# A change to a kernel

A Trainium2 kernel in raw Bass. Each change is traced through the code before it is run; then its result is given, and at the end why.

## The inputs

From the reference program:

~~~python
kernel_name = 'mk_gps_d1_gnn_r16_30f205'
~~~

The reference program's inputs, by name, type and shape:

~~~text
x: float32 [6250, 256]
src: int32 [100000]
dst: int32 [100000]
edge_weight: float32 [100000]
L0_gnn_Ws: float32 [4, 256, 64]
L0_gnn_bs: float32 [4, 64]
L0_gnn_aw: float32 [4, 129]
L0_gnn_ab: float32 [4]
L0_mix_Wq: float32 [4, 256, 256]
L0_mix_Wk: float32 [4, 256, 256]
L0_mix_Wv: float32 [4, 256, 256]
L0_mix_Wo: float32 [4, 256, 256]
L0_mix_bo: float32 [4, 256]
L0_mix_ln1_g: float32 [4, 256]
L0_mix_ln1_b: float32 [4, 256]
L0_mix_W1: float32 [4, 256, 1024]
L0_mix_b1: float32 [4, 1024]
L0_mix_W2: float32 [4, 1024, 256]
L0_mix_b2: float32 [4, 256]
L0_mix_ln2_g: float32 [4, 256]
L0_mix_ln2_b: float32 [4, 256]
L0_ffn_W_fx: float32 [256, 512]
L0_ffn_b_fx: float32 [512]
L0_ffn_W_x: float32 [256, 512]
L0_ffn_b_x: float32 [512]
L0_ffn_W_slice: float32 [64, 64]
L0_ffn_b_slice: float32 [64]
L0_ffn_W_q: float32 [64, 64]
L0_ffn_W_k: float32 [64, 64]
L0_ffn_W_v: float32 [64, 64]
L0_ffn_W_out: float32 [512, 256]
L0_ffn_b_out: float32 [256]
L0_ffn_temperature: float32 [1, 8, 1, 1]
~~~

## The kernel

This version passes the check below. Parts that the changes do not touch are left out, as marked.

~~~python
import numpy as np
import concourse.bass as bass
from concourse import mybir
from contextlib import ExitStack
F32, BF16, I32 = mybir.dt.float32, mybir.dt.bfloat16, mybir.dt.int32
ALU, ACT, AX = mybir.AluOpType, mybir.ActivationFunctionType, mybir.AxisListType
P = 128
def build_program(nc, x, src, dst, edge_weight, Ws, bs, aw, ab, Wq, Wk, Wv, Wo, bo, ln1_g, ln1_b, W1, b1, W2, b2,
                  ln2_g, ln2_b, W_fx, b_fx, W_x, b_x, W_slice, b_slice, W_q, W_k, W_v, W_out, b_out,
                  temperature, out):
    N, D = x.shape
    NE = src.shape[0]
    HG, _, DG = Ws.shape
    DEPTH, FF = b1.shape
    HM = 8
    DH = D // HM
    HF = temperature.shape[1]
    DF = W_slice.shape[0]
    G = W_slice.shape[1]
    SL = HF * G
    PAIRS = HF // 2
    R = 125
    NT = N // R
    assert NT * R == N and DF == 64 and G == 64 and DH == 32 and D == 256 and FF == 1024
    GT = 4
    groups = [(t, min(GT, NT - t)) for t in range(0, NT, GT)]
    NGR = len(groups)
    KC = D // P
    FB = FF // P
    QKV = 3 * D
    SCALE_MIX = float(DH) ** -0.25
    SCALE_FFN = float(DF) ** -0.5
    LAST = DEPTH - 1
    tiles = lambda s: groups[s][1]
    cols_of = lambda s: groups[s][1] * R
    pairs = lambda s: groups[s][1] // 2
    ER = 125
    EC = NE // ER
    assert ER * EC == NE
    HALF = -(-EC // 2)
    TE = 4
    TH = TE // 2
    BLK, HB = TE * P, TH * P
    NB = -(-((NE + NT * (HB - 1)) // HB) // 2)
    NH = 2 * NB
    SLOTS = NB * TE
    ROW = HG * DG + HG
    WF = ROW + HG
    TJ = next(j for j in range(1, NH + 1) if NH % j == 0 and NH // j <= P)
    TP = NH // TJ
    RC = -(-SLOTS // P)
    COUNT_STEP = 4 + NT // 2 + 3
    HALF_STEPS = NT // 4 + 1
    SORT_STEPS = COUNT_STEP + 1 + 2 * HALF_STEPS
    stages = []
    def put(us, stage, *at):
        stages.append(((stage, *at), us))
    def feed_forward_up(l, s):
        put(1.05 * tiles(s) / GT, "h2_t", l, s)
        for f in range(FB):
            put(1.7 * tiles(s) / GT, "up", l, s, f)
    def feed_forward_down(l, s, i):
        for h in range(2):
            put(1.75, "down", l, s, i, h)
    def attend(l, s, i):
        put(1.8, "attend", l, s, i)
    def keys(l, s):
        put(1.05 * tiles(s) / GT, "h1_t", l, s)
        put(3.5 * tiles(s) / GT, "keys", l, s)
    def queries(l, s):
        for i in range(pairs(s)):
            put(1.8, "queries", l, s, i)
    def turn(stage, l, s):
        put(1.05 * tiles(s) / GT, stage, l, s)
    def context(l, s):
        put(3.7 * tiles(s) / GT, "context", l, s)
    now = lambda: sum(us for _, us in stages)
    END, PRE = NGR - 1, NGR - 2
    def last_groups(l):
        queries(l, PRE)
        context(l, PRE)
        keys(l, END)
        put(0.0, "q_norm", l, PRE)
        queries(l, END)
        turn("q_t", l, PRE)
        turn("ek_t", l, END)
        context(l, END)
        put(12.0, "finish", l)
        put(0.0, "q_norm", l, END)
        turn("q_t", l, END)
    for s in range(NGR):
        put(1.05, "x_t", s)
        if s >= 2:
            turn("ek_t", 0, s - 2)
        if s >= 1:
            put(1.05, "h1_t", 0, s - 1)
        if s >= 2:
            context(0, s - 2)
        if s >= 1:
            put(3.5, "keys", 0, s - 1)
        if s >= 2:
            turn("q_t", 0, s - 2)
        if 1 <= s <= PRE:
            queries(0, s - 1)
        put(1.15 * tiles(s), "feats", s)
        if 1 <= s <= PRE:
            put(0.0, "q_norm", 0, s - 1)
    mixed = now()
    turn("ek_t", 0, PRE)
    last_groups(0)
    for l in range(DEPTH):
        for s in range(2):
            for i in range(pairs(s)):
                attend(l, s, i)
            put(0.0, "ln2", l, s) if s == 0 else None
        feed_forward_up(l, 0)
        put(0.0, "ln2", l, 1)
        for s in range(1, NGR + 1):
            if 2 <= s < NGR:
                attend(l, s, 0)
                if l < LAST:
                    put(0.0, "q_norm", l + 1, s - 2)
                    turn("ek_t", l + 1, s - 2)
                for i in range(1, pairs(s)):
                    attend(l, s, i)
                put(0.0, "ln2", l, s)
                if l < LAST:
                    context(l + 1, s - 2)
            for i in range(tiles(s - 1)):
                feed_forward_down(l, s - 1, i)
                if i == 0 and 2 <= s < NGR and l < LAST:
                    turn("q_t", l + 1, s - 2)
                if i == 0 and s == NGR and l < LAST:
                    turn("ek_t", l + 1, PRE)
            put(0.0, "h1" if l < LAST else "total", *((l, s - 1) if l < LAST else (s - 1,)))
            if s < NGR:
                feed_forward_up(l, s)
                if l < LAST:
                    keys(l + 1, s - 1)
                    if s < END:
                        queries(l + 1, s - 1)
        if l < LAST:
            last_groups(l + 1)
    added = now()
    beside = []
    at = 20.0
    for k in range(SORT_STEPS):
        beside.append((at, ("sort", k)))
        at += 16.0 if at < mixed else 7.5
        if k == COUNT_STEP + HALF_STEPS:
            sorted_half = at
    edges_at = sorted_half + 1.45 * EC + 10.0
    beside.append((edges_at, ("edges",)))
    beside.append((edges_at + 25.0, ("rows",)))
    OTHERS_US = {"context": lambda l, s: 0.9, "keys": lambda l, s: 2.2 * tiles(s) / GT, "queries": lambda *a: 1.4,
                 "q_norm": lambda l, s: 3.0 * tiles(s) / GT, "attend": lambda *a: 0.7, "up": lambda *a: 0.5,
                 "ln2": lambda l, s: 4.5 * tiles(s) / GT, "down": lambda *a: 0.2, "finish": lambda l: 12.0,
                 "h1": lambda l, s: 4.5 * tiles(s) / GT, "total": lambda s: 1.2 * tiles(s) / GT}
    spare, most, at, room = [], 0.0, 0.0, 0.0
    for item, us in stages:
        inside = edges_at + 45.0 <= at <= added - 20.0
        spare.append(most if inside else None)
        at += us
        if inside:
            room += us - (OTHERS_US[item[0]](*item[1:]) if item[0] in OTHERS_US else 0.0)
            most = max(most, room)
    apart = most / (NB + 4)
    blocks = []
    for k in range(NB + 4):
        blocks.append((k * apart, ("edge", k)))
        if 2 <= k <= NB + 1:
            blocks.append(((k + 0.5) * apart, ("edge_exp", k)))
    beside.append((added - 6.0, ("join", 0)))
    order, at = [], 0.0
    for (item, us), free in zip(stages, spare):
        while blocks and free is not None and blocks[0][0] <= free:
            order.append(blocks.pop(0)[1])
        whole = item[0] != "down" or item[3:] == (0, 0) or item[3] % 2 == 0 and item[4] == 0
        while beside and beside[0][0] <= at and (whole or beside[0][1] != ("sort", COUNT_STEP)):
            if beside[0][1] == ("join", 0):
                order += [block for _, block in blocks]
                blocks = []
            order.append(beside.pop(0)[1])
        order.append(item)
        at += us
    order += [item for _, item in beside]
    for s in range(NGR + 1):
        if s < NGR:
            order.append(("slice_logits", s))
        if s + 1 < NGR:
            order.append(("join", s + 1))
        if s >= 1:
            order.append(("slice_sums", s - 1))
        if s < NGR:
            order.append(("slice_norm", s))
    order.append(("tokens",))
    for s in range(NGR):
        order.append(("output", s))
    A_FILLS = {"setup": lambda *a: 1 + PAIRS, "x_t": lambda *a: KC, "ek_t": lambda l, s: pairs(s), "q_t": lambda *a: KC,
               "h1_t": lambda *a: KC, "keys": lambda *a: KC, "feats": lambda s: tiles(s), "finish": lambda *a: KC + 1,
               "h2_t": lambda *a: KC, "up": lambda *a: 1, "rows": lambda: 2 * -(-RC // 4), "slice_logits": lambda *a: KC,
               "slice_sums": lambda *a: PAIRS, "tokens": lambda: PAIRS + 6 + PAIRS // 2}
    V_FILLS = {"setup": lambda *a: PAIRS, "context": lambda *a: 1, "queries": lambda *a: 1, "attend": lambda *a: 1,
               "down": lambda l, s, i, h: i % 2 * h, "finish": lambda *a: 1,
               "slice_logits": lambda s: tiles(s), "slice_sums": lambda *a: PAIRS // 2,
               "tokens": lambda: PAIRS + 1, "output": lambda s: pairs(s)}
    a_at, v_at, na, nv = {}, {}, 0, 0
    for item in [("setup",), *order]:
        a_at[item], v_at[item] = na, nv
        na += A_FILLS[item[0]](*item[1:]) if item[0] in A_FILLS else 0
        nv += V_FILLS[item[0]](*item[1:]) if item[0] in V_FILLS else 0
        nv += item == ("sort", COUNT_STEP)
    dram = lambda name, shape, dt=F32: nc.dram_tensor(name, shape, dt, kind="Internal").ap()
    table_d = dram("gather_table", (N, ROW))
# ... lines 215 to 218 left out
    x_d = [dram(f"residual{i}", (N, D)) for i in range(2)]
    q_d = dram("queries", (NGR, P, KC * GT * R))
    sw_d = dram("slice_weights", (NGR, P, PAIRS * GT * R))
    bias_d = dram("bias_parts", (3, 2 * DEPTH * D + D), BF16)
    wls_d = dram("slice_logit_weights", (P, KC * SL))
    ctx = ExitStack()
    with ctx:
        sb = lambda name, shape, dt=F32: ctx.enter_context(nc.sbuf_tensor(name, shape, dt))
        sem = lambda name: ctx.enter_context(nc.semaphore(name))
# ... lines 228 to 234 left out
        BFEAT, BSL, BO = 0, WF, WF + SL
        B2 = BO + DEPTH * D
        BOUT = B2 + DEPTH * D
        NBIAS = BOUT + D
        bias3 = sb("bias3", [3, NBIAS], BF16)
        cols = sb("cols", [P, P])
        NLN = DEPTH * KC
        NCOL = 4 * NLN + DEPTH * FB + PAIRS
# ... lines 243 to 245 left out
        W1_sb = sb("W1_sb", [P, KC * FF])
        W2_sb = sb("W2_sb", [P, FB * D])
        xs = [sb(f"xs{i}", [R, GT * D]) for i in range(3)]
        h1b = [sb(f"h1_{i}", [R, GT * D]) for i in range(2)]
# ... lines 250 to 256 left out
        qT_in = sb("qT_in", [P, KC * GT * R])
        gT = sb("gT", [P, FB * GT * R])
        ACC = max(NT * ROW, 13000)
        acc = sb("acc", [P, ACC])
        arena = sb("arena", [P, max(3 * SLOTS + 4 * TE * ROW + 4 * TE * R + 4 * BLK // 2, 8448 + PAIRS * GT * R)])
        as3 = sb("as3", [P, NT * 3 * HG], BF16)
        awe = sb("awe", [P, HG])
# ... lines 264 to 273 left out
        bank_a = [ctx.enter_context(nc.psum_tensor(f"bank_a{i}", [P, 512], F32)) for i in range(3)]
        bank_v = [ctx.enter_context(nc.psum_tensor(f"bank_v{i}", [P, 512], F32)) for i in range(3)]
        bank_e = [ctx.enter_context(nc.psum_tensor(f"bank_e{i}", [P, 512], F32)) for i in range(2)]
        ps_sum = [b[0:R, 0:ROW] for b in bank_e]
        ps_as = bank_e[0][:, 272:272 + TE * 3 * HG]
        NA, NV = len(bank_a), len(bank_v)
        col_ln = lambda kind, l, c: cols[:, kind * NLN + l * KC + c:kind * NLN + l * KC + c + 1]
        col_b1 = lambda l, f: cols[:, 4 * NLN + l * FB + f:4 * NLN + l * FB + f + 1]
        bias_rows = lambda at, n: bias3[:, at:at + n]
        bc = lambda ap, shape: ap.to_broadcast(shape)
# ... lines 284 to 296 left out
        KB = DEPTH * D // P
        NFLAT = 2 * KB + KC
# ... lines 299 to 316 left out
        SA = 0
        def carve(n, rows=ER):
            nonlocal SA
            SA += n
            return acc[0:rows, SA - n:SA]
# ... lines 322 to 370 left out
        NSW = len(sw_in)
# ... lines 372 to 374 left out
        UT = gT[:, 0:KC * SL].rearrange("p (c g) -> p c g", c=KC)
# ... lines 376 to 401 left out
        a_full, a_done, v_full, v_done = sem("a_full"), sem("a_done"), sem("v_full"), sem("v_done")
# ... lines 403 to 408 left out
        q_set, k_diff, k_bias, kh_set = sem("q_set"), sem("k_diff"), sem("k_bias"), sem("kh_set")
# ... lines 410 to 413 left out
        q_exp, k_alpha, w_relu, w_exp, sw_exp, lg_exp = (sem("q_exp"), sem("k_alpha"), sem("w_relu"), sem("w_exp"),
                                                         sem("sw_exp"), sem("lg_exp"))
        nth = lambda p, s: NGR * p + s + 1
# ... lines 417 to 424 left out
        queries_end = lambda l, s: v_end("queries", l, s, pairs(s) - 1)
        down_end = lambda l, s: v_end("down", l, s, tiles(s) - 1, 1)
# ... lines 427 to 441 left out
        def _(e):
            def load_x(p, s, source):
                slot, _ = x_loaded(p, s)
                if use(p, s) >= 3:
                    before = divmod(use(p, s) - 3, NGR)
                    if before[0] <= DEPTH:
                        e.wait_ge(*x_stored(*before))
                    else:
                        e.wait_ge(join_set, before[1] + 1)
                    if before[0] < DEPTH:
                        e.wait_ge(h1_set, nth(*before))
                e.dma_start(tiles_of(x_of(p, s), s), node_rows(source, s)).then_inc(slot, 16)
            def store_x(p, s, d):
                slot, _ = x_stored(p, s)
                e.dma_start(node_rows(d, s), tiles_of(x_of(p, s), s)).then_inc(slot, 16)
            def load_rows(d_sem, to, of, c):
                e.dma_start(to.rearrange("p (c n) -> p c n", c=c), of.rearrange("(c p) n -> p c n", p=P))\
                    .then_inc(d_sem, 16)
            def load_qkv(l):
                for j, a in enumerate((Wq, Wk, Wv)):
                    e.dma_start(weights(l)[:, :, j * D:(j + 1) * D], a[l].rearrange("(c p) n -> p c n", p=P))\
                        .then_inc(d_wqkv[l % 2], 16)
            def fetch_x(l, s):
                e.wait_ge(*x_stored(l, s))
                load_x(l + 1, s, x_d[l % 2])
            def load_xo(s):
                e.dma_start(tiles_of(xo, s), node_rows(x, s)).then_inc(d_xo, 16)
            def fetch_sw(s):
                n, k = cols_of(s), s % NSW
                if s < NSW:
                    e.wait_ge(d_sw, 16 * NGR)
                    e.wait_ge(v_done, v_end("slice_sums", NGR - 1))
                else:
                    e.wait_ge(v_done, v_end("output", s - NSW))
                e.dma_start(by_pair(sw_in[k])[:, :, 0:n], by_pair(sw_d[s])[:, :, 0:n]).then_inc(d_swin[k], 16)
# ... lines 477 to 509 left out
            for stage, *at in order:
# ... lines 511 to 529 left out
                elif stage == "q_t":
                    l, s = at
                    e.wait_ge(a_done, a_end("q_t", l, s))
                    if l:
                        e.wait_ge(*q_loaded(l - 1, s))
# ... lines 535 to 562 left out
                elif stage == "finish":
                    l, = at
                    if l == LAST:
                        e.wait_ge(a_done, a_end("finish", LAST))
                        e.wait_ge(d_wls, 16)
                        e.dma_start(wls, wls_d).then_inc(d_wls_in, 16)
                        load_xo(0)
                elif stage == "h2_t" and at[1] == 0:
                    l, _ = at
                    if l < LAST:
                        e.wait_ge(a_done, a_end("finish", l))
                        load_rows(d_wo, Wo_sb[:, :], Wo[l + 1], KC)
                        if l:
                            load_qkv(l + 1)
                elif stage == "down" and at[2:] == [0, 0]:
# ... lines 578 to 582 left out
                    if s == END and l < LAST:
                        e.wait_ge(a_done, a_end("up", l, NGR - 1, FB - 1))
                        load_rows(d_w1, W1_sb[:, :], W1[l + 1], KC)
                elif stage == "h1":
# ... lines 587 to 608 left out
                elif stage == "tokens":
                    e.wait_ge(a_done, a_end("up", LAST, NGR - 1, FB - 1))
                    load_rows(d_wfx, W1_sb[:, 0:KC * SL], W_fx, KC)
                    e.wait_ge(v_done, down_end(LAST, NGR - 1))
                    load_rows(d_wout, W2_sb[:, 0:PAIRS * D], W_out, PAIRS)
                    e.dma_start(bfx, b_fx.partition_broadcast(P)).then_inc(d_bfx, 16)
                    e.wait_ge(wbd_zero, 1)
                    for j, a in enumerate((W_q, W_k, W_v)):
                        for i in range(2):
                            e.dma_start(Wo_sb[i * 64:(i + 1) * 64, j * P + i * 64:j * P + (i + 1) * 64], a)\
# ... lines 619 to 627 left out
            for i in range(3):
                e.wait_ge(d_out[i], 16 * sum(use(DEPTH + 2, s) % 3 == i for s in range(NGR)))
        @block.gpsimd
        def _(e):
            steps = 0
            def step(instruction):
                nonlocal steps
                instruction.then_inc(p_step, 1)
                steps += 1
                e.wait_ge(p_step, steps)
            def normalise(s):
                X, stats = by_tile(x_of(0, s)[:, :]), st_x[s % 2]
                e.wait_ge(x_stat, s + 1)
                for i in range(tiles(s)):
                    o = e.tensor_scalar(X[:, i, :], X[:, i, :], stats[0:R, 32 + 2 * i:33 + 2 * i],
                                        stats[0:R, 56 + i:57 + i], ALU.subtract, ALU.mult)
                o.then_inc(x_norm, 1)
            def gather(j):
                for i in range(TE):
                    e.indirect_dma_start(g_of(j)[:, i, :], None, table_d,
                                         bass.IndirectOffsetOnAxis(ap=rec[:, TE * j + i, 0:1].bitcast(I32), axis=0))\
                        .then_inc(d_g[j % 4], 16)
# ... lines 650 to 661 left out
            for stage, *at in order:
# ... lines 663 to 671 left out
                elif stage == "sort" and at[0] in (COUNT_STEP + HALF_STEPS, COUNT_STEP + 2 * HALF_STEPS):
# ... lines 673 to 675 left out
                    for f in range((h - 1) * HALF, min(EC, h * HALF)):
                        e.indirect_dma_start(rec_d, bass.IndirectOffsetOnAxis(ap=pos_i[:, f:f + 1], axis=0),
                                             r3[:, f, :], None).then_inc(d_rec, 16)
                elif stage == "edges":
                    e.wait_ge(d_recload, 16)
                    e.wait_ge(d_table, 16 * NGR)
                    for j in range(min(4, NB)):
                        gather(j)
                elif stage == "edge" and 4 <= at[0] < NB:
                    e.wait_ge(e_full[1], at[0] - 3)
                    gather(at[0])
        @block.scalar
        def _(e):
            def full(n):
                e.wait_ge(a_full, n + 1)
                return bank_a[n % NA]
            def evict(n, to, of, func=ACT.Copy, **k):
                e.activation(to, of, func, **k).then_inc(a_done, 1)
            def transposed(n, to, nt, affine=None):
                for c in range(KC):
                    b = full(n + c)
                    o = to[:, c * GT * R:c * GT * R + nt * R]
                    if affine:
                        evict(n + c, o, b[:, 0:nt * R], ACT.Identity, scale=affine[0](c), bias=affine[1](c))
                    else:
                        evict(n + c, o, b[:, 0:nt * R])
            def fetch_q(l, s):
                e.wait_ge(d_q, q_stored(l, s))
                if s == 1:
                    e.wait_ge(v_done, queries_end(l, PRE))
                elif (l, s) == (LAST, 3):
                    e.wait_ge(d_q, q_stored(LAST, END))
                elif s == 2:
                    e.wait_ge(v_done, attend_end(l, 0))
                elif s:
                    e.wait_ge(v_done, attend_end(l, s - 2 if l == LAST else s - 1))
                elif l:
                    e.wait_ge(v_done, attend_end(l - 1, END))
                e.dma_start(by_chunk(qT_of(l, s)[:, :])[:, :, 0:cols_of(s)], q_rows(s))\
                    .then_inc(q_loaded(l, s)[0], 16)
# ... lines 716 to 719 left out
                b = full(n + 1 + q)
                evict(n + 1 + q, wxT[:, q, :], b[:, 0:D])
            for item in order:
                stage, *at = item
                n = a_at[item]
                if stage == "x_t":
                    transposed(n, hT2, tiles(at[0]))
                elif stage == "feats":
                    s, = at
                    if s:
                        e.wait_ge(d_table, 16 * s)
                        e.wait_ge(asf_set, s)
                    for i in range(tiles(s)):
                        b = full(n + i)
                        evict(n + i, fv[:, i, :], b[0:R, 0:WF])
                elif stage == "h1_t":
                    l, s = at
                    transposed(n, h1T_of(s), tiles(s), (lambda c: col_ln(0, l, c), lambda c: col_ln(1, l, c)))
                    if s == END:
                        fetch_q(l, 1)
                elif stage == "down" and at[2:] == [0, 0]:
                    l, s = at[:2]
                    if l < LAST and 1 <= s <= PRE:
                        fetch_q(*((l, s + 2) if s < PRE else (l + 1, 0)))
                    elif l == LAST and 1 <= s and s + 3 < NGR:
                        fetch_q(l, s + 3)
                elif stage == "h2_t":
                    l, s = at
                    if s == 0:
                        fetch_q(l, 2)
                        if l == LAST:
                            fetch_q(l, 3)
                    transposed(n, hT2, tiles(s), (lambda c: col_ln(2, l, c), lambda c: col_ln(3, l, c)))
                elif stage == "queries" and at[2] == pairs(at[1]) - 1:
                    l, s, _ = at
                    o = qn_of(s)[:, 0:tiles(s) * D]
                    e.wait_ge(v_done, queries_end(l, s))
                    e.activation(o, o, ACT.Exp, scale=SCALE_MIX).then_inc(q_exp, 1)
                elif stage == "keys":
                    l, s = at
                    if s:
                        e.wait_ge(k_diff, (NGR - 1) * l + s)
                        e.activation(kstate["al"], kstate["al"], ACT.Exp, scale=SCALE_MIX).then_inc(k_alpha, 1)
                    e.wait_ge(k_bias, nth(l, s))
                    for c in range(KC):
                        b = full(n + c)
                        evict(n + c, ekT[:, c * GT * R:c * GT * R + cols_of(s)], b[:, 0:cols_of(s)], ACT.Exp,
                              bias=kstate["nb"][:, c:c + 1], scale=SCALE_MIX, accum_out=kstate["sg"][:, c:c + 1])
                elif stage == "ek_t":
                    l, s = at
                    for i in range(pairs(s)):
                        b = full(n + i)
                        evict(n + i, ek[:, 2 * i * D:(2 * i + 2) * D], b[0:R, :])
                elif stage == "q_t":
                    l, s = at
                    if nth(l, s) > 1:
                        e.wait_ge(d_q, 16 * (nth(l, s) - 1))
                    transposed(n, qT_out, tiles(s))
                    if (l, s) == (0, 4):
                        fetch_q(0, 0)
                elif stage == "finish":
                    l, = at
                    for k in range(KC):
                        b = full(n + k)
                        evict(n + k, khT[:, k * D:(k + 1) * D], b[:, 0:D], ACT.Identity, scale=col_ln(0, l, k),
                              bias=col_ln(1, l, k))
                    b = full(n + KC)
                    evict(n + KC, M_sb[:, :], b[:, 0:KC * D])
                elif stage == "up":
                    l, s, f = at
                    b = full(n)
                    evict(n, gT[:, f * GT * R:f * GT * R + cols_of(s)], b[:, 0:cols_of(s)], ACT.Gelu, bias=col_b1(l, f))
                elif stage == "rows":
                    for to in (rowsT, ewT):
                        for i in range(0, RC, 4):
                            b, k = full(n), min(4, RC - i)
                            if i + k == RC:
                                k -= 1
                                e.activation(to[0:rest, whole, :], b[0:rest, k * P:(k + 1) * P], ACT.Copy)
                            evict(n, to[:, i:i + k, :], b[:, 0:k * P].rearrange("p (c n) -> p c n", n=P))
                            n += 1
                elif stage == "edge":
                    k, = at
                    if k == 0:
                        e.wait_ge(d_rows, 16 * 8)
                    for j in (range(2) if k == 0 else range(k + 1, min(k + 2, NB))):
                        if j >= 4:
                            e.wait_ge(e_full[0], j - 3)
                        e.dma_start(ohT_ring[j % 4][0:R, :], row_numbers(j)).then_inc(rows_in(j)[0], 16)
                        e.dma_start(ohT_ring[j % 4][R:P, :], weight_parts(j)).then_inc(rows_in(j)[0], 16)
                elif stage == "edge_exp":
                    j = at[0] - 2
                    e.wait_ge(sc_set, j + 1)
                    e.activation(sc_of(j), sc_of(j), ACT.Relu).then_inc(w_relu, 1)
                    e.wait_ge(w_relu, j + 1)
                    e.activation(g_of(j)[:, :, HG * DG:ROW], sc_of(j).rearrange("p (t h) -> p t h", h=HG), ACT.Exp,
                                 scale=-1.0 / 20.0).then_inc(w_exp, 1)
                elif stage == "slice_logits":
                    s, = at
                    o = sws[s % 2][:, 0:tiles(s) * SL]
                    transposed(n, hT1, tiles(s))
# ... lines 821 to 830 left out
                elif stage == "tokens":
# ... lines 832 to 834 left out
                    n += PAIRS
                    for i, to in enumerate((tokT, qTs, kTs, vs)):
                        b = full(n + i)
                        evict(n + i, to, b[:, :])
                    e.wait_ge(lg_set, 1)
                    e.activation(lg, lg, ACT.Exp, scale=SCALE_FFN).then_inc(lg_exp, 1)
                    for i, to in enumerate((pT, osT)):
                        b = full(n + 4 + i)
                        evict(n + 4 + i, to, b[:, :])
# ... lines 844 to 847 left out
        def _(e):
            steps = 0
            def step(instruction):
                nonlocal steps
                instruction.then_inc(v_step, 1)
                steps += 1
                e.wait_ge(v_step, steps)
            def full(n):
                e.wait_ge(v_full, n + 1)
                return bank_v[n % NV]
            def statistics(X, nt, stats):
                for i in range(nt):
                    o = e.bn_stats(stats[0:R, 6 * i:6 * i + 6], X[:, i, :])
                step(o)
                for i in range(nt):
                    o = e.bn_aggr(stats[0:R, 32 + 2 * i:34 + 2 * i], stats[0:R, 6 * i:6 * i + 6])
                step(o)
                mv = stats[0:R, 32:32 + 2 * nt].rearrange("p (t k) -> p k t", k=2)
                return rsqrt(stats[0:R, 56:56 + nt], mv[:, 1, :], nt)
            def rsqrt(y, var, nt):
                negh, a = nwt[0:R, 0:nt], nwt[0:R, 8:8 + nt]
                step(e.tensor_scalar(negh, var, 1e-5, -0.5, ALU.add, ALU.mult))
                step(e.tensor_scalar(y.bitcast(I32), negh.bitcast(I32), -0.5, 519526879.0, ALU.mult, ALU.add))
                for k in range(3):
                    step(e.tensor_tensor(a, y, y, ALU.mult))
                    step(e.tensor_tensor(a, a, negh, ALU.mult))
                    o = e.scalar_tensor_tensor(y, a, 1.5, y, ALU.add, ALU.mult)
                    if k < 2:
                        step(o)
                return o
            def normalise(X, to, nt):
                step(statistics(X, nt, st))
                for i in range(nt):
                    o = e.tensor_scalar(to[:, i, :], X[:, i, :], st[0:R, 32 + 2 * i:33 + 2 * i],
                                        st[0:R, 56 + i:57 + i], ALU.subtract, ALU.mult)
                return o
            def input_statistics(s):
                if s >= 2:
                    e.wait_ge(x_norm, s - 1)
                e.wait_ge(*x_loaded(0, s))
                nt, stats = tiles(s), st_x[s % 2]
                y, q, var = stats[0:R, 56:56 + nt], stats[0:R, 48:48 + nt], stats[0:R, 33:33 + 2 * nt:2]
                statistics(by_tile(x_of(0, s)[:, :]), nt, stats).then_inc(x_stat, 1)
                e.wait_ge(x_stat, s + 1)
                step(e.tensor_tensor(q, y, y, ALU.mult))
                step(e.tensor_tensor(q, q, var, ALU.mult))
                step(rsqrt(stats[0:R, 60:60 + nt], q, nt))
            def sort_step(k):
                LOG = EC.bit_length()
                SHIFT, NPAIR = 1 << LOG, NT // 2
# ... lines 898 to 900 left out
                if k == 1:
                    e.wait_ge(d_edges, 48)
                    step(e.tensor_copy(srcf, src_i))
                    step(e.tensor_scalar(bucket, srcf, 1.0 / R, None, ALU.mult))
                    step(e.tensor_copy(pos_i, bucket))
                    step(e.tensor_copy(bucket, pos_i))
# ... lines 907 to 916 left out
                elif k == 3:
                    step(e.tensor_scalar(pos_i, bucket, 1.0, None, ALU.mult))
                    step(e.tensor_scalar(odd_i, pos_i, 1, None, ALU.bitwise_and))
                    step(e.tensor_scalar(pos_i, pos_i, 1, None, ALU.logical_shift_right))
                    step(e.tensor_copy(pair, pos_i))
                    step(e.tensor_scalar(weight, odd_i, float(SHIFT - 1), 1.0, ALU.mult, ALU.add))
# ... lines 923 to 962 left out
                elif k > COUNT_STEP:
# ... lines 964 to 968 left out
                    if at == HALF_STEPS - 1:
                        hi = low[:, h]
                        step(e.tensor_tensor(rank[:, h], rank[:, h], offs[:, h], ALU.add))
                        step(e.tensor_copy(pos_i[:, h], rank[:, h]))
                        step(e.tensor_scalar(hi, pos_i[:, h], 7, None, ALU.logical_shift_right))
                        step(e.tensor_scalar(pos_i[:, h], pos_i[:, h], P - 1, None, ALU.bitwise_and))
                        e.scalar_tensor_tensor(pos_i[:, h], pos_i[:, h], float(SLOTS), hi, ALU.mult, ALU.add)\
                            .then_inc(pos_set, 1)
            def weigh(j):
                g = g_of(j)
                gf = g[:, :, 0:HG * DG].rearrange("p t (h o) -> p t h o", h=HG)
                e.wait_ge(w_exp, j + 1)
                e.tensor_tensor(gf, gf, bc(g[:, :, HG * DG:ROW].unsqueeze(3), [P, TE, HG, DG]), ALU.mult)\
                    .then_inc(p_set, 1)
            def one_hot(j):
                e.tensor_tensor(oh_ring[j % 4].rearrange("p (t r) -> p t r", t=TE),
                                bc(iota_row[:, :].unsqueeze(1), [P, TE, R]),
                                bc(rec[:, TE * j:TE * j + TE, 1:2], [P, TE, R]), ALU.is_equal).then_inc(oh_set, 1)
            def one_hot_T(j):
                e.wait_ge(*rows_in(j))
                e.tensor_scalar(ohT_ring[j % 4][0:R, :], ohT_ring[j % 4][0:R, :], iota_part[0:R, :], None, ALU.is_equal)\
                    .then_inc(ohT_set, 1)
            def scores(j):
                sc = sc_of(j).rearrange("p (t h) -> p t h", h=HG)
                e.wait_ge(*gathered(j))
                e.tensor_tensor(sc, sc, g_of(j)[:, :, HG * DG:ROW], ALU.add).then_inc(sc_set, 1)
# ... lines 995 to 1017 left out
            e.wait_ge(d_ws, 64)
            step(e.tensor_scalar(rtemp, rtemp, 0.1, 5.0, ALU.max, ALU.min))
            step(e.reciprocal(rtemp, rtemp))
            e.wait_ge(a_done, 1)
# ... lines 1022 to 1024 left out
            for q in range(PAIRS):
                b = full(n + q)
                for i in range(2):
                    h = 2 * q + i
                    to = braw[:, BSL + h * G:BSL + (h + 1) * G]
                    for c in range(KC):
                        e.tensor_scalar(wls_v[:, c, h * G:(h + 1) * G], b[:, c * P + i * G:c * P + (i + 1) * G],
                                        rtemp[:, h:h + 1], None, ALU.mult)
                    step(e.tensor_tensor(to, b[0:3, 256 + i * G:256 + (i + 1) * G], bsl_sb, ALU.add))
                    o = e.tensor_scalar(to, to, rtemp[0:3, h:h + 1], None, ALU.mult)
                o.then_inc(v_done, 1)
            pm = lambda i: part_mask[:, i:i + 1]
# ... lines 1037 to 1039 left out
            e.wait_ge(p_const, 1)
            step(e.tensor_scalar(braw, bhi, pm(0), None, ALU.mult))
            step(e.tensor_copy(bhi, bres))
            step(e.tensor_tensor(bres, bres, bhi, ALU.subtract))
# ... lines 1044 to 1051 left out
            for item in order:
                stage, *at = item
                n = v_at[item]
                if stage == "x_t":
                    s, = at
                    if s + 1 < NGR:
                        input_statistics(s + 1)
                elif stage == "feats":
                    s, = at
                    X, to = by_tile(x_of(0, s)[:, :]), by_tile(h1_of(0, s)[:, :])
                    e.wait_ge(x_norm, s + 1)
                    for i in range(tiles(s)):
                        o = e.tensor_scalar(to[:, i, :], X[:, i, :], st_x[s % 2][0:R, 60 + i:61 + i], None, ALU.mult)
                    o.then_inc(h1_set, 1)
                    e.wait_ge(a_done, a_end("feats", s))
                    t0 = groups[s][0]
                    e.tensor_copy(asf[:, t0 * HG:(t0 + tiles(s)) * HG].rearrange("p (t h) -> p t h", h=HG),
                                  fv[:, 0:tiles(s), ROW:WF]).then_inc(asf_set, 1)
                elif stage == "keys":
                    l, s = at
                    m, mg, al = kstate["m"], kstate["mg"], kstate["al"]
                    na = a_at[item]
                    for c in range(KC):
                        e.wait_ge(a_full, na + c + 1)
                        o = e.tensor_reduce(mg[:, c:c + 1], bank_a[(na + c) % NA][:, 0:cols_of(s)], AX.X, ALU.max)
                    step(o)
                    if s == 0:
                        step(e.tensor_copy(m, mg))
                    else:
                        step(e.tensor_tensor(mg, mg, m, ALU.max))
                        e.tensor_tensor(al, m, mg, ALU.subtract).then_inc(k_diff, 1)
                        e.wait_ge(k_diff, (NGR - 1) * l + s)
                        step(e.tensor_copy(m, mg))
                    e.tensor_scalar(kstate["nb"], m, -SCALE_MIX, None, ALU.mult).then_inc(k_bias, 1)
                elif stage == "queries":
                    l, s, i = at
                    b = full(n)
                    bv = b[0:R, :].rearrange("p (a d) -> p a d", d=DH)
                    mx = qst[0:R, 2 * i * HM:(2 * i + 2) * HM]
                    if i == 0 and nth(l, s) > 1:
                        e.wait_ge(q_set, nth(l, s) - 1)
                    step(e.tensor_reduce(mx, bv, AX.X, ALU.max))
                    e.tensor_tensor(qn_of(s)[:, 2 * i * D:(2 * i + 2) * D].rearrange("p (a d) -> p a d", d=DH), bv,
                                    bc(mx.unsqueeze(2), [R, 2 * HM, DH]), ALU.subtract).then_inc(v_done, 1)
                elif stage == "q_norm":
                    l, s = at
                    qa = qn_of(s)[:, 0:tiles(s) * D].rearrange("p (a d) -> p a d", d=DH)
                    sm = qst[0:R, 0:tiles(s) * HM]
                    e.wait_ge(q_exp, nth(l, s))
                    step(e.tensor_reduce(sm, qa, AX.X, ALU.add))
                    step(e.reciprocal(sm, sm))
                    e.tensor_tensor(qa, qa, bc(sm.unsqueeze(2), [R, tiles(s) * HM, DH]), ALU.mult).then_inc(q_set, 1)
                elif stage == "context":
                    l, s = at
                    e.wait_ge(a_done, a_end("keys", l, s))
                    if s == 0:
                        e.tensor_copy(kstate["s"], kstate["sg"])
                    else:
                        e.wait_ge(k_alpha, (NGR - 1) * l + s)
                        step(e.tensor_tensor(kstate["s"], kstate["s"], kstate["al"], ALU.mult))
                        e.tensor_tensor(kstate["s"], kstate["s"], kstate["sg"], ALU.add)
                    b = full(n)
                    if s == 0:
                        e.tensor_copy(kh[:, :], b[:, :]).then_inc(v_done, 1)
                    else:
                        for c in range(KC):
                            o = e.scalar_tensor_tensor(kh[:, c * D:(c + 1) * D], kh[:, c * D:(c + 1) * D],
                                                       kstate["al"][:, c:c + 1], b[:, c * D:(c + 1) * D], ALU.mult,
                                                       ALU.add)
                        o.then_inc(v_done, 1)
                elif stage == "finish":
                    l, = at
                    rs = kst[:, 12:14]
                    e.wait_ge(v_done, v_end("context", l, END))
                    step(e.reciprocal(rs, kstate["s"]))
                    for c in range(KC):
                        o = e.tensor_scalar(kh[:, c * D:(c + 1) * D], kh[:, c * D:(c + 1) * D], rs[:, c:c + 1], None,
                                            ALU.mult)
                    o.then_inc(kh_set, 1)
# ... lines 1131 to 1133 left out
                    o.then_inc(v_done, 1)
                elif stage == "attend":
                    l, s, i = at
                    if i == 0:
                        e.wait_ge(*x_loaded(l + 1, s))
                    b, xa = full(n), x_of(l + 1, s)[:, 2 * i * D:(2 * i + 2) * D]
                    e.tensor_tensor(xa, b[0:R, :], xa, ALU.add).then_inc(v_done, 1)
                elif stage == "ln2":
                    l, s = at
                    if s == 1:
                        e.wait_ge(a_done, a_end("h2_t", l, 0))
                    e.wait_ge(v_done, attend_end(l, s))
                    normalise(by_tile(x_of(l + 1, s)[:, :]), by_tile(h2b[:, :]), tiles(s)).then_inc(h2_set, 1)
                elif stage == "down" and at[2] % 2 and at[3]:
                    l, s, i, _ = at
                    b, xa = full(n), x_of(l + 1, s)[:, (i - 1) * D:(i + 1) * D]
                    e.tensor_tensor(xa, b[0:R, :], xa, ALU.add).then_inc(v_done, 1)
                elif stage == "h1":
                    l, s = at
                    e.wait_ge(v_done, down_end(l, s))
# ... lines 1154 to 1182 left out
                elif stage == "edge":
# ... lines 1184 to 1187 left out
                    if k < 3:
                        a, b = (NT * ROW * i // 3 for i in (k, k + 1))
                        step(e.memset(acc[0:R, a:b], 0.0))
                    if 3 <= k <= NB + 2:
                        weigh(k - 3)
                    if k >= 2:
                        e.wait_ge(e_full[0], k - 1)
                    if 2 <= k <= NB + 1:
                        o = e.tensor_reduce(sc_of(k).rearrange("p (t h) -> p t h", h=HG),
                                            ps_as.rearrange("p (t k h) -> p t h k", t=TE, k=3), AX.X, ALU.add)
                        if k < 4:
                            o.then_inc(e_done[0], 1)
                    if k >= 4:
                        if k > NB + 2:
                            e.wait_ge(e_done[1], k - 4)
                        for h in range(2):
# ... lines 1204 to 1208 left out
                    elif k >= 2:
                        e.wait_ge(e_done[0], k - 1)
                    if 2 <= k <= NB + 1:
                        scores(k - 2)
                    if k < NB:
                        one_hot(k)
                        one_hot_T(k)
                    if 3 <= k <= NB + 2:
                        row_at = [e.value_load(tids[0:1, i:i + 1], min_val=0, max_val=(NT - 1) * ROW)
                                  for i in (2 * (k - 3), 2 * (k - 3) + 1)]
                elif stage == "total":
                    s, = at
                    X, ov = tiles_of(x_of(DEPTH, s), s), tiles_of(xo, s)
                    e.wait_ge(d_xo, 16 * (s + 1))
                    e.wait_ge(v_done, down_end(LAST, s))
                    e.tensor_tensor(X, X, ov, ALU.add).then_inc(tot_set, 1)
                elif stage == "join":
# ... lines 1226 to 1229 left out
                    if s == 0:
                        e.wait_ge(e_done[1], NB)
                    step(e.reciprocal(gr, a[:, :, HG * DG:ROW]))
                    f = a[:, :, 0:HG * DG].rearrange("p t (h o) -> p t h o", h=HG)
# ... lines 1234 to 1300 left out
                elif stage == "output":
                    s, = at
                    t0 = groups[s][0]
                    X = x_of(DEPTH + 2, s)
# ... lines 1305 to 1312 left out
        def _(e):
            def into_a(n):
                if n >= NA:
                    e.wait_ge(a_done, n - NA + 1)
                return bank_a[n % NA]
            def into_v(n):
                if n >= NV:
                    e.wait_ge(v_done, n - NV + 1)
                return bank_v[n % NV]
            def transposed(n, X, nt):
                for c in range(KC):
                    b = into_a(n + c)
                    for i in range(nt):
                        o = e.transpose(b[:, i * R:(i + 1) * R], X[:, i, c * P:(c + 1) * P], ident[0:R, 0:R])
                    o.then_inc(a_full, 1)
# ... lines 1328 to 1346 left out
            for item in order:
# ... lines 1348 to 1353 left out
                elif stage == "h1_t":
                    l, s = at
                    e.wait_ge(h1_set, nth(l, s))
                    transposed(na, by_tile(h1_of(l, s)[:, :]), tiles(s))
                elif stage == "h2_t":
                    l, s = at
                    e.wait_ge(h2_set, nth(l, s))
                    transposed(na, by_tile(h2b[:, :]), tiles(s))
                elif stage == "feats":
# ... lines 1363 to 1384 left out
                elif stage == "keys":
# ... lines 1386 to 1389 left out
                    for c in range(KC):
                        b = into_a(na + c)
                        for k in range(KC):
                            if c == 0:
                                e.wait_ge(a_done, a_at[("h1_t", l, s)] + k + 1)
                            o = e.matmul(b[:, 0:n], W[:, k, D + c * P:D + (c + 1) * P], hv[:, k, 0:n], start=k == 0,
                                         stop=k == KC - 1)
                        o.then_inc(a_full, 1)
                elif stage == "ek_t":
                    l, s = at
                    kv = by_chunk(ekT[:, :])
                    e.wait_ge(a_done, a_end("keys", l, s))
                    for i in range(tiles(s)):
                        if i % 2 == 0:
# ... lines 1404 to 1409 left out
                elif stage == "q_t":
                    l, s = at
                    e.wait_ge(q_set, nth(l, s))
                    transposed(na, by_tile(qn_of(s)), tiles(s))
                elif stage == "context":
                    l, s = at
                    h1 = h1_of(l, s)
                    b = into_v(nv)
                    e.wait_ge(a_done, a_end("ek_t", l, s))
                    for c in range(KC):
                        for i in range(tiles(s)):
# ... lines 1421 to 1424 left out
                elif stage == "finish":
                    l, = at
                    W = weights(l)
# ... lines 1428 to 1452 left out
                elif stage == "attend":
                    l, s, p = at
                    qv = by_chunk(qT_of(l, s)[:, :])
                    if s == 0:
                        e.wait_ge(a_done, a_end("finish", l))
                    e.wait_ge(*q_loaded(l, s))
                    b = into_v(nv)
# ... lines 1460 to 1465 left out
                elif stage == "up":
# ... lines 1467 to 1471 left out
                    for k in range(KC):
                        if f == 0:
                            e.wait_ge(a_done, a_at[("h2_t", l, s)] + k + 1)
                        o = e.matmul(b[:, 0:n], W[:, k, f * P:(f + 1) * P], hv[:, k, 0:n], start=k == 0, stop=k == KC - 1)
                    o.then_inc(a_full, 1)
                elif stage == "down":
                    l, s, i, h = at
                    gv = gT[:, :].rearrange("p (f n) -> p f n", f=FB)
                    if i == 0 and h == 0:
                        e.wait_ge(a_done, a_end("up", l, s, FB - 1))
                        if s == 0:
                            e.wait_ge(d_w2, 16 * (l + 1))
# ... lines 1484 to 1537 left out
                elif stage == "slice_logits":
                    s, = at
                    hv = by_chunk(hT1[:, :])
                    e.wait_ge(h1_set, nth(DEPTH, s))
                    transposed(na, by_tile(h3[s % 3][:, :]), tiles(s))
                    if s == 0:
# ... lines 1544 to 1643 left out
_INS = ["x", "src", "dst", "edge_weight", "L0_gnn_Ws", "L0_gnn_bs", "L0_gnn_aw", "L0_gnn_ab", "L0_mix_Wq",
# ... lines 1645 to 1648 left out
def kernel(**inputs):
# ... lines 1650 to 1653 left out
    for name in _INS:
        a = np.ascontiguousarray(inputs[name])
        arrays[f"in_{name}"] = a
        args.append(nc.dram_tensor(f"in_{name}", a.shape, mybir.dt.from_np(a.dtype), kind="ExternalInput").ap())
    out = nc.dram_tensor("out_0", inputs["x"].shape, F32, kind="ExternalOutput").ap()
# ... lines 1659 to 1662 left out
~~~

## The check

Each version is built for the chip and then run in the instruction-level simulator with its race detector on. The run must end, and the outputs must be finite and agree with the reference within bounds. A version can fail by a data race, a semaphore race, a deadlock, NaN or inf, wrong values, a read of memory that it has not written, or a refusal by the build. The simulator fills memory that was never written with NaN and refuses most reads of bytes that still belong to an earlier tile.

## Change 1, to the kernel above

~~~diff
--- before.py
+++ after.py
@@ -79,32 +79,30 @@
     def last_groups(l):
         queries(l, PRE)
         context(l, PRE)
-        keys(l, END)
+        put(1.05 * tiles(END) / GT, "h1_t", l, END)
+        put(0.0, "q_exp", l, PRE)
+        put(3.5 * tiles(END) / GT, "keys", l, END)
+        queries(l, END)
         put(0.0, "q_norm", l, PRE)
-        queries(l, END)
+        turn("ek_t", l, END)
+        put(0.0, "q_exp", l, END)
+        context(l, END)
         turn("q_t", l, PRE)
-        turn("ek_t", l, END)
-        context(l, END)
         put(12.0, "finish", l)
-        put(0.0, "q_norm", l, END)
-        turn("q_t", l, END)
+    between = []
     for s in range(NGR):
         put(1.05, "x_t", s)
         if s >= 2:
             turn("ek_t", 0, s - 2)
-        if s >= 1:
-            put(1.05, "h1_t", 0, s - 1)
-        if s >= 2:
+            turn("q_t", 0, s - 2)
             context(0, s - 2)
         if s >= 1:
-            put(3.5, "keys", 0, s - 1)
-        if s >= 2:
-            turn("q_t", 0, s - 2)
+            keys(0, s - 1)
         if 1 <= s <= PRE:
             queries(0, s - 1)
+            put(0.0, "q_exp", 0, s - 1)
+            put(0.0, "q_norm", 0, s - 1)
         put(1.15 * tiles(s), "feats", s)
-        if 1 <= s <= PRE:
-            put(0.0, "q_norm", 0, s - 1)
     mixed = now()
     turn("ek_t", 0, PRE)
     last_groups(0)
@@ -112,9 +110,15 @@
         for s in range(2):
             for i in range(pairs(s)):
                 attend(l, s, i)
-            put(0.0, "ln2", l, s) if s == 0 else None
-        feed_forward_up(l, 0)
+            if s == 0:
+                put(0.0, "ln2", l, 0)
+        put(0.0, "q_norm", l, END)
+        put(1.05, "h2_t", l, 0)
+        turn("q_t", l, END)
+        between.append(len(stages))
         put(0.0, "ln2", l, 1)
+        for f in range(FB):
+            put(1.7, "up", l, 0, f)
         for s in range(1, NGR + 1):
             if 2 <= s < NGR:
                 attend(l, s, 0)
@@ -139,6 +143,8 @@
                     keys(l + 1, s - 1)
                     if s < END:
                         queries(l + 1, s - 1)
+                        put(0.0, "q_exp", l + 1, s - 1)
+        between.append(len(stages))
         if l < LAST:
             last_groups(l + 1)
     added = now()
@@ -152,19 +158,14 @@
     edges_at = sorted_half + 1.45 * EC + 10.0
     beside.append((edges_at, ("edges",)))
     beside.append((edges_at + 25.0, ("rows",)))
-    OTHERS_US = {"context": lambda l, s: 0.9, "keys": lambda l, s: 2.2 * tiles(s) / GT, "queries": lambda *a: 1.4,
-                 "q_norm": lambda l, s: 3.0 * tiles(s) / GT, "attend": lambda *a: 0.7, "up": lambda *a: 0.5,
-                 "ln2": lambda l, s: 4.5 * tiles(s) / GT, "down": lambda *a: 0.2, "finish": lambda l: 12.0,
-                 "h1": lambda l, s: 4.5 * tiles(s) / GT, "total": lambda s: 1.2 * tiles(s) / GT}
-    spare, most, at, room = [], 0.0, 0.0, 0.0
-    for item, us in stages:
-        inside = edges_at + 45.0 <= at <= added - 20.0
-        spare.append(most if inside else None)
+    spare, at, room = [], 0.0, 0.0
+    for i, (item, us) in enumerate(stages):
+        inside = edges_at + 45.0 <= at <= added - 20.0 and sum(b <= i for b in between) % 2 == 1
+        spare.append(room if inside else None)
         at += us
         if inside:
-            room += us - (OTHERS_US[item[0]](*item[1:]) if item[0] in OTHERS_US else 0.0)
-            most = max(most, room)
-    apart = most / (NB + 4)
+            room += us
+    apart = room / (NB + 4)
     blocks = []
     for k in range(NB + 4):
         blocks.append((k * apart, ("edge", k)))
@@ -750,8 +751,8 @@
                         if l == LAST:
                             fetch_q(l, 3)
                     transposed(n, hT2, tiles(s), (lambda c: col_ln(2, l, c), lambda c: col_ln(3, l, c)))
-                elif stage == "queries" and at[2] == pairs(at[1]) - 1:
-                    l, s, _ = at
+                elif stage == "q_exp":
+                    l, s = at
                     o = qn_of(s)[:, 0:tiles(s) * D]
                     e.wait_ge(v_done, queries_end(l, s))
                     e.activation(o, o, ACT.Exp, scale=SCALE_MIX).then_inc(q_exp, 1)
@@ -1088,8 +1089,9 @@
                     b = full(n)
                     bv = b[0:R, :].rearrange("p (a d) -> p a d", d=DH)
                     mx = qst[0:R, 2 * i * HM:(2 * i + 2) * HM]
-                    if i == 0 and nth(l, s) > 1:
-                        e.wait_ge(q_set, nth(l, s) - 1)
+                    last = nth(l, s) - (2 if s == END else 1)
+                    if i == 0 and last:
+                        e.wait_ge(q_set, last)
                     step(e.tensor_reduce(mx, bv, AX.X, ALU.max))
                     e.tensor_tensor(qn_of(s)[:, 2 * i * D:(2 * i + 2) * D].rearrange("p (a d) -> p a d", d=DH), bv,
                                     bc(mx.unsqueeze(2), [R, 2 * HM, DH]), ALU.subtract).then_inc(v_done, 1)
@@ -1097,6 +1099,8 @@
                     l, s = at
                     qa = qn_of(s)[:, 0:tiles(s) * D].rearrange("p (a d) -> p a d", d=DH)
                     sm = qst[0:R, 0:tiles(s) * HM]
+                    if s == PRE:
+                        e.wait_ge(v_done, queries_end(l, END))
                     e.wait_ge(q_exp, nth(l, s))
                     step(e.tensor_reduce(sm, qa, AX.X, ALU.add))
                     step(e.reciprocal(sm, sm))
~~~

### Trace

1. The hunks in order.
 - `last_groups`: `h1_t`, a new stage `q_exp`, `keys` and `queries(l, END)` now come before `q_norm(l, PRE)`. `q_norm` and `q_t` of END leave this list. Touched: qn_of, qst, qT_out, ek, `q_exp`, `q_set`, and the bank_a fill numbers.
 - First loop: `turn("q_t", 0, s-2)` moves ahead of `context` and `keys`. `q_exp` and `q_norm` of s-1 move ahead of `feats`.
 - Start of a layer: `q_norm(l, END)`, `h2_t(l, 0)` and `q_t(l, END)` now follow the attends of groups 0 and 1. Then come `ln2(l, 1)` and the `up` stages.
 - Feed-forward loop: `q_exp` is put after `queries(l+1, s-1)`, and `between` marks are added.
 - Spacing of edge blocks: room is counted only between marks.
 - Scalar: the exponential moves from the last `queries` stage to the `q_exp` stage.
 - Vector `queries`: the `q_set` wait becomes nth-2 for END.
 - Vector `q_norm`: for PRE there is a new wait on `queries_end(l, END)`.

2. Does every group get exactly one `q_exp`, in nth order? For layer 0 the loop gives s-1 for 1 <= s <= PRE, which is groups 0 to PRE-1, and `last_groups` adds PRE and END. Later layers take s-1 for `s < END`, which is 0 to PRE-1, again followed by PRE and END. Each group is covered once and in order, so `e.wait_ge(q_exp, nth(l, s))` in `q_norm` matches. Each `q_exp` stage follows all pairs of its `queries`, and `e.wait_ge(v_done, queries_end(l, s))` closes the read of qn. The operand and function are unchanged.

3. Can the changed `q_set` wait stall Vector? With layer 0, group 0, nth is 1, so last is 0 and there is no wait. With group 1, last is 1, and `q_norm(0, 0)` comes earlier in the order. For END, last is nth-2, the count after `q_norm(l, PRE-1)`. The loops issue that one at s = PRE in layer 0 and at s = END in the feed-forward loop. For group 0 of layer l+1, last is the count after `q_norm(l, END)`, which now follows the attends of group 1 in layer l and comes before `queries(l+1, 0)`. None of these waits stalls.

4. Is qst corrupted, since `queries(l, END)` now runs before `q_norm(l, PRE)`? Both use qst on Vector: mx holds maxima, sm holds sums. A maximum is consumed by the subtract inside its own stage. `q_norm(PRE)` writes sm only after `e.wait_ge(v_done, queries_end(l, END))`, which is the completion of the last such subtract. That wait is met, because `queries(l, END)` is ahead of it on Vector and on Tensor. In the other direction, queries(l, END) could meet sm of `q_norm(PRE-1)`, and the nth-2 wait covers it.

5. Does qn of PRE survive `queries(l, END)`? The earlier order also wrote END's queries before `turn("q_t", l, PRE)`, so qn_of must separate the two groups. The definition is left out. If END's queries go to the buffer of PRE-1, their write follows `q_t(l, PRE-1)` on Tensor, and `full(n)` requires a later matmul. The Trainium skill, on TensorE, says matmuls start and complete in program order, so the transposes' reads are over.

6. `q_t(l, END)` moved behind `h2_t(l, 0)`. Which code waits for END's stored queries? Scalar in `q_t` waits `d_q` at 16*(nth-1) and then evicts into qT_out. Sync in `q_t` waits `e.wait_ge(a_done, a_end("q_t", l, s))`, and the lines after it, partly left out, hold the store. One store therefore adds 16 to `d_q` per group, and END's store needs Scalar's END evictions.

7. `fetch_q` begins with `e.wait_ge(d_q, q_stored(l, s))`. Its special branch is `elif (l, s) == (LAST, 3): e.wait_ge(d_q, q_stored(LAST, END))`. The definition of q_stored is left out. By the `16 * (nth(l, s) - 1)` wait, the count with END stored is 16*nth(LAST, END).

8. Where is `fetch_q(LAST, 3)` called? It is in Scalar's `h2_t` branch: `if s == 0: fetch_q(l, 2)`, then `if l == LAST: fetch_q(l, 3)`. Both precede `transposed(n, hT2, ...)`. The new order for l = LAST is attends of groups 0 and 1, `q_norm(LAST, END)`, `h2_t(LAST, 0)`, `q_t(LAST, END)`. Running Scalar:
 - `fetch_q(LAST, 2)` waits `attend_end(LAST, 0)`, whose attends are ahead, so it can pass if their loads arrive.
 - `fetch_q(LAST, 3)` skips the s == 1 branch and takes the special branch, waiting for `d_q` to reach END's count.
 - At that moment Scalar has evicted `q_t` only through (LAST, PRE), so `d_q` can reach only 16*(nth(LAST, END)-1).

9. Can another engine supply the missing 16? Tensor can run ahead into bank_a, at most three fills beyond `a_done`, and may even write `q_t(LAST, END)` into a bank. But `evict(n + c, ...)` into qT_out is Scalar work that sits behind the blocked wait. Sync's store waits for `a_done` at `a_end("q_t", LAST, END)`, which only Scalar's `evict` raises. The cycle is: Scalar `h2_t(LAST, 0)` waits for `d_q`; `d_q` waits for Sync's store; the store waits for Scalar's `q_t(LAST, END)`, queued behind `h2_t`. In the old order `last_groups` put `q_t(l, END)` before the attends, so the wait was reachable. No hunk alters `fetch_q` or this call.

10. A similar place: `if (l, s) == (0, 4): fetch_q(0, 0)`. If END were 4, `attend(0, 0, 0)` would wait on `q_loaded(0, 0)` ahead of the `q_t` that fetches it, an earlier hang. This stays conditional here. For END above 4 the fetch comes before the attends. Either way the class is the same.

11. The remaining places. `fetch_q(l, 1)` at `h1_t` END waits `queries_end(l, PRE)`, and those queries are ahead. `last_groups` places `ek_t(END)` before `context(END)`, as required by `a_end("ek_t", l, s)`. `keys` of END follows `context(l, PRE)`, so kstate sg and al are consumed on Vector before `mg` and `al` are rewritten, while `k_bias` holds Scalar. Fewer slots for edge blocks only change placement: unplaced blocks are flushed at `join` 0.

12. The weighing: the cycle of steps 8 and 9 holds on every schedule for the last layer, because it lies in one engine's own queue order. No ordering fault was established before it. The left-out buffer definitions leave some chance that a race is reported earlier. The forecast is a hang, with Scalar stuck in `fetch_q(LAST, 3)`, or earlier if END is 4.

Verdict before the run: it deadlocks (chance of passing: 4 in 100).

### Result

The version deadlocked.

~~~text
DeadlockException: Deadlock detected!
simulate(): machine quiescent with 9 timeline(s) still parked — deadlock:
  Core 0: ACT waits for SP, SP waits for ACT.
  Core 0: ACT is stuck at I-9105 (DMACopy, kernel.py:715): d_q (Sem132) is 816 and must be >= 832. SP I-614 (DMACopy, kernel.py:536) would add 16, but comes 1 instruction after I-613, where SP is stuck.
  Core 0: SP is stuck at I-613 (EventSemaphore, just before kernel.py:536): a_done (Sem154) is 897 and must be >= 901. ACT I-9107 (Activation, kernel.py:694) would add 1, but comes 1 instruction after I-9105, where ACT is stuck; 221 more instructions would add to it.
  Core 0: PE is stuck at I-38164 (Matmult, kernel.py:1330): a_done (Sem154) is 897 and must be >= 898. ACT I-9107 (Activation, kernel.py:694) would add 1, but comes 1 instruction after I-9105, where ACT is stuck; 221 more instructions would add to it.
  Core 0: PL is stuck at I-4608 (RegisterMove, just before kernel.py:648): e_full1 (Sem158) is 96 and must be >= 97. PE I-38195 (Matmult, kernel.py:1536) would add 1, but comes 17 instructions after I-38164, where PE is stuck; 123 more instructions would add to it.
  Core 0: DVE is stuck at I-21046 (EventSemaphore, just before kernel.py:861): a_done (Sem154) is 897 and must be >= 899. ACT I-9107 (Activation, kernel.py:694) would add 1, but comes 1 instruction after I-9105, where ACT is stuck; 221 more instructions would add to it.
~~~

## Trying a fix

Steps 8 and 9: ACT I-9105 is `fetch_q(l, 3)` wanting `d_q` 832 over 816; SP I-614 adds the missing 16 after `a_done` 901, namely 897 plus two `h2_t` fills and two `q_t` fills. The fetch must follow `q_t(LAST, END)`.

~~~diff
--- before.py
+++ after.py
@@ -749,6 +749,4 @@
                     if s == 0:
                         fetch_q(l, 2)
-                        if l == LAST:
-                            fetch_q(l, 3)
                     transposed(n, hT2, tiles(s), (lambda c: col_ln(2, l, c), lambda c: col_ln(3, l, c)))
                 elif stage == "q_exp":
@@ -779,4 +777,6 @@
                     if (l, s) == (0, 4):
                         fetch_q(0, 0)
+                    if (l, s) == (LAST, END):
+                        fetch_q(l, 3)
                 elif stage == "finish":
                     l, = at
~~~

ACT now evicts both `q_t(LAST, END)` fills before waiting for `d_q` 832, so `a_done` reaches 901 and SP, already at that wait, can store. The fetch keeps its waits and its place between `fetch_q(l, 2)` and the fetches at `down`. It still precedes `attend(LAST, 3, 0)`. The remaining risk is a race over a buffer defined in left-out lines, or a later fault hidden by the hang. A pass is likely. Chance of passing: 86 in 100.

The patched version passed the check.

The run confirms that the cycle is gone and that no further fault shows in the simulator; the patched version was not run on a chip. The patch cures the fault and keeps the whole change. Scalar's `up` evictions of group 0 in the last layer queue behind Sync's store of END, as they did before the change. `fetch_q(0, 0)` at `(0, 4)` would need mending only if END were 4 or less.

## Why change 1 failed

The deciding rule comes from the code: one engine's instruction stream cannot pass its own wait, so a wait must come after every instruction of that stream on which its count depends. The Trainium skill's DMA page says that a DMA's semaphore wait happens on the issuing sequencer, so a chip would hang too (not run). Before the change, `last_groups` put `q_t` of END before the attends and `h2_t`, which protected the call.

The trace in hindsight. The forecast of a hang was right. Steps 7, 8 and 9 decided it, and they hold: step 7 inferred the count of the left-out `q_stored`, and the message bears it out.

Step 12 places the cycle "in one engine's own queue order"; more exactly, it needs Scalar's order together with Sync's wait for Scalar's evictions.

Step 1 says that `q_exp` of s-1 moved ahead of `feats`; the exponential already stood there, in Scalar's last `queries` stage, and only `q_norm` moved. Step 5 left `qn_of` open, and the hang does not settle it for the failing version; the patched version has the same order there and passed the simulator. Step 6 leaned on Sync's partly left-out store, which the message now names. Step 10's conditional earlier hang did not occur: the run reached the last layer, so END is not 4.

To carry over. When a stage is moved later in a shared order list, look for every wait, on each engine that works on the stage, that needs its result directly or through another engine, special-case branches such as `(l, s) == (LAST, 3)` included, and check that each still comes after the moved stage.
